# Fold products reordered to alternate between the two head halves, with separate even and odd fold semaphores

A Trainium2 kernel in raw Bass, reviewed for correctness before it was run.

## The reference

~~~python
import numpy as np
import jax
import jax.numpy as jnp
def _softmax(x, axis=-1):
    return jax.nn.softmax(x, axis=axis)
def _gelu(x):
    return jax.nn.gelu(x, approximate=True)
def _silu(x):
    return jax.nn.silu(x)
def _sigmoid(x):
    return jax.nn.sigmoid(x)
def _layernorm(x, axis=-1, eps=1e-05):
    m = jnp.mean(x, axis=axis, keepdims=True)
    v = jnp.var(x, axis=axis, keepdims=True)
    return (x - m) / jnp.sqrt(v + eps)
def _scatter_add(tgt, idx, src, axis=0):
    return tgt.at[idx].add(src)
def _segment_sum(src, seg, n):
    return jax.ops.segment_sum(src, seg, n)
kernel_name = 'mk_xattn_ffn_d1_seqx_r4_242909'
def setup_inputs(seed: int=0):
    np.random.seed(seed)
    _w = jnp.asarray
    def _rec_inputs():
        import jax
        import jax.numpy as jnp
        _rk = jax.random.key(seed)
        x = 7.22e-05 + 1 * jax.random.normal(jax.random.fold_in(_rk, 1), (4, 1024, 256), jnp.float32)
        _lenS = 1024 - jax.random.randint(jax.random.fold_in(_rk, 7), (4,), 0, max(1, 1024 // 4) + 1, jnp.int32)
        _lenS2 = 77 - jax.random.randint(jax.random.fold_in(_rk, 8), (4,), 0, max(1, 77 // 4) + 1, jnp.int32)
        _ctx_1024P = jax.random.normal(jax.random.fold_in(_rk, 11), (4, 16, 256), jnp.float32)
        _ctx_1024c = jax.random.dirichlet(jax.random.fold_in(_rk, 511), 0.3 * jnp.ones((16,), jnp.float32), (4, 77))
        _ctx_1024t = jnp.einsum('bsk,bkd->bsd', _ctx_1024c, _ctx_1024P)
        _ctx_1024t = _ctx_1024t * jax.lax.rsqrt(jnp.mean(jnp.square(_ctx_1024t)) + 1e-12) * 0.953939
        ctx_1024 = 4.13588e-05 + 0.999923 * (_ctx_1024t + 0.3 * jax.random.normal(jax.random.fold_in(_rk, 611), (4, 77, 256), jnp.float32))
        fside_1x16xSxS2_0 = 8.74812e-05 + 1.00005 * jax.random.normal(jax.random.fold_in(_rk, 12), (1, 16, 1024, 77), jnp.float32)
        _validS = jnp.arange(1024)[None, :] < _lenS[:, None]
        _validS2 = jnp.arange(77)[None, :] < _lenS2[:, None]
        _causal = jnp.tril(jnp.ones((1024, 1024), dtype=bool))
        mask_Bx1x1xS2_ff0 = jnp.where(jnp.ones((4, 1, 1, 77), dtype=bool), 0.0, -1000000000.0).astype(jnp.float32)
        return (x, ctx_1024, fside_1x16xSxS2_0, mask_Bx1x1xS2_ff0)
    x, ctx_1024, fside_1x16xSxS2_0, mask_Bx1x1xS2_ff0 = _rec_inputs()
    def _L0_xattn_setup():
        import jax, jax.numpy as jnp
        import numpy as np
        HIDDEN = 256
        NUM_HEADS = 16
        HEAD_DIM = 64
        key = jax.random.key(seed)
        ks = jax.random.split(key, 8)
        B, Sq, Skv = (4, 512, 512)
        scale = 1.0 / np.sqrt(HIDDEN)
        inp = {'q_hidden_states': jax.random.normal(ks[0], (B, Sq, HIDDEN), jnp.float32), 'kv_hidden_states': jax.random.normal(ks[1], (B, Skv, HIDDEN), jnp.float32), 'attention_bias': jax.random.normal(ks[2], (1, NUM_HEADS, Sq, Skv), jnp.float32), 'attention_mask': jnp.zeros((B, 1, 1, Skv), jnp.float32), 'Wq': jax.random.normal(ks[3], (HIDDEN, NUM_HEADS * HEAD_DIM), jnp.float32) * scale, 'Wk': jax.random.normal(ks[4], (HIDDEN, NUM_HEADS * HEAD_DIM), jnp.float32) * scale, 'Wv': jax.random.normal(ks[5], (HIDDEN, NUM_HEADS * HEAD_DIM), jnp.float32) * scale, 'Wo': jax.random.normal(ks[6], (NUM_HEADS * HEAD_DIM, HIDDEN), jnp.float32) * scale}
        return inp
    _L0_xattn_all = _L0_xattn_setup()
    _L0_xattn_in = {k: v for k, v in _L0_xattn_all.items() if k in ('Wq', 'Wk', 'Wv', 'Wo')}
    del _L0_xattn_all
    def _L0_ffn_setup():
        import jax, jax.numpy as jnp
        import numpy as np
        import math
        BETA = 0.9
        THRESHOLD = 1.0
        NUM_STEPS = 5
        ALPHA = 2.0
        @jax.custom_vjp
        def spike_fn(u):
            return (u > 0).astype(u.dtype)
        def _spike_fwd(u):
            return (spike_fn(u), u)
        def _spike_bwd(u, g):
            s = jnp.pi / 2.0 * ALPHA * u
            return (g * (ALPHA / 2.0) / (1.0 + s * s),)
        spike_fn.defvjp(_spike_fwd, _spike_bwd)
        key = jax.random.key(seed)
        k1, k2, k3 = jax.random.split(key, 3)
        n_embd = 256
        x = jax.random.normal(k1, (4, 512, n_embd), dtype=jnp.float32)
        W_fc = jax.random.normal(k2, (4 * n_embd, n_embd), dtype=jnp.float32) / math.sqrt(n_embd)
        W_proj = jax.random.normal(k3, (n_embd, 4 * n_embd), dtype=jnp.float32) / math.sqrt(4 * n_embd)
        return {'x': x, 'W_fc': W_fc, 'W_proj': W_proj}
    _L0_ffn_all = _L0_ffn_setup()
    _L0_ffn_in = {k: v for k, v in _L0_ffn_all.items() if k in ('W_fc', 'W_proj')}
    del _L0_ffn_all
    return {'x': x, 'ctx_1024': ctx_1024, 'fside_1x16xSxS2_0': fside_1x16xSxS2_0, 'mask_Bx1x1xS2_ff0': mask_Bx1x1xS2_ff0, 'L0_xattn_Wq': _L0_xattn_in['Wq'], 'L0_xattn_Wk': _L0_xattn_in['Wk'], 'L0_xattn_Wv': _L0_xattn_in['Wv'], 'L0_xattn_Wo': _L0_xattn_in['Wo'], 'L0_ffn_W_fc': _L0_ffn_in['W_fc'], 'L0_ffn_W_proj': _L0_ffn_in['W_proj']}
def reference(x, ctx_1024, fside_1x16xSxS2_0, mask_Bx1x1xS2_ff0, L0_xattn_Wq, L0_xattn_Wk, L0_xattn_Wv, L0_xattn_Wo, L0_ffn_W_fc, L0_ffn_W_proj):
    import jax
    import jax.numpy as jnp
    def _L0_xattn_ref(q_hidden_states, kv_hidden_states, attention_bias, attention_mask, Wq, Wk, Wv, Wo):
        import jax, jax.numpy as jnp
        import numpy as np
        HIDDEN = 256
        NUM_HEADS = 16
        HEAD_DIM = 64
        B, Sq, D = q_hidden_states.shape
        Skv = kv_hidden_states.shape[1]
        H, Dh = (NUM_HEADS, HEAD_DIM)
        q = (q_hidden_states @ Wq).reshape(B, Sq, H, Dh)
        k = (kv_hidden_states @ Wk).reshape(B, Skv, H, Dh)
        v = (kv_hidden_states @ Wv).reshape(B, Skv, H, Dh)
        bias = attention_bias + attention_mask
        scores = jnp.einsum('bqhd,bkhd->bhqk', q, k) + bias
        probs = jax.nn.softmax(scores, axis=-1)
        attn = jnp.einsum('bhqk,bkhd->bqhd', probs, v)
        attn = attn.reshape(B, Sq, H * Dh)
        return attn @ Wo
    def _L0_ffn_ref(x, W_fc, W_proj):
        import jax, jax.numpy as jnp
        import numpy as np
        import math
        BETA = 0.9
        THRESHOLD = 1.0
        NUM_STEPS = 5
        ALPHA = 2.0
        @jax.custom_vjp
        def spike_fn(u):
            return (u > 0).astype(u.dtype)
        def _spike_fwd(u):
            return (spike_fn(u), u)
        def _spike_bwd(u, g):
            s = jnp.pi / 2.0 * ALPHA * u
            return (g * (ALPHA / 2.0) / (1.0 + s * s),)
        spike_fn.defvjp(_spike_fwd, _spike_bwd)
        h = jnp.square(jax.nn.relu(jnp.einsum('bsd,fd->bsf', x, W_fc)))
        y = jnp.einsum('bsf,df->bsd', h, W_proj)
        def step(mem, _):
            reset = jax.lax.stop_gradient(spike_fn(mem - THRESHOLD))
            mem_new = BETA * mem + y - reset * THRESHOLD
            spk = spike_fn(mem_new - THRESHOLD)
            return (mem_new, spk)
        mem0 = jnp.zeros_like(y)
        _, spks = jax.lax.scan(step, mem0, None, length=NUM_STEPS)
        return jnp.sum(spks, axis=0) / NUM_STEPS
    x = x + _L0_xattn_ref(_layernorm(x, axis=-1), ctx_1024, fside_1x16xSxS2_0, mask_Bx1x1xS2_ff0, L0_xattn_Wq, L0_xattn_Wk, L0_xattn_Wv, L0_xattn_Wo)
    x = x + _L0_ffn_ref(_layernorm(x, axis=-1), L0_ffn_W_fc, L0_ffn_W_proj)
    return x
_drawn_inputs = setup_inputs
def setup_inputs(seed=0):
    import zlib
    import numpy as np
    out = dict(_drawn_inputs(seed))
    spreads = {}
    factors = {}
    for name, (base, spread) in spreads.items():
        noise = np.random.default_rng([zlib.crc32(name.encode()), seed]).standard_normal(out[name].shape)
        drawn = base * np.exp(spread * noise) if base else spread * noise
        out[name] = jnp.asarray(drawn.astype(out[name].dtype))
    for name, factor in factors.items():
        out[name] = (out[name] * factor).astype(out[name].dtype)
    return out
~~~

## The kernel before

This version passed the check below.

Parts that the change does not touch are left out, as marked.

~~~python
from contextlib import ExitStack
import numpy as np
import concourse.bass as bass
from concourse import mybir
ALU = mybir.AluOpType
ACT = mybir.ActivationFunctionType
F32 = mybir.dt.float32
F32R = mybir.dt.float32r
AX_X = mybir.AxisListType.X
P = 128
B, SEQ, D = 4, 1024, 256
H, DH, KV = 16, 64, 77
F = 1024
HK = H * KV
DC = D // P
FC = F // P
PAIRS = B // 2 * SEQ // P
HALF = PAIRS // 2
HP = H * DH // P
CHUNKS = -(-HK // P)
LAST = HK - (CHUNKS - 1) * P
BANK = 512
EPS = 1e-5
BETA, THRESHOLD, NUM_STEPS = 0.9, 1.0, 5
SCORE_COLS = [(c, min(c + BANK, HK)) for c in range(0, HK, BANK)]
CHUNK_GROUPS = [range(c, min(c + 4, CHUNKS)) for c in range(0, CHUNKS, 4)]
PER_BANK = BANK // (2 * KV)
HEAD_GROUPS = [range(i, min(i + PER_BANK, HP)) for i in range(0, HP, PER_BANK)]
FOLD_STEPS = [(c, r, heads) for c in range(DC) for r in range(2) for heads in HEAD_GROUPS]
WK_HALVES = [slice(0, HP // 2 * P), slice(HP // 2 * P, HP * P)]
FOLDS, PER_CHUNK = len(FOLD_STEPS), len(FOLD_STEPS) // DC
PASSES = [(0, 0), (0, 1), (1, 0)]
def spike_count(y):
    one, beta = np.float32(THRESHOLD), np.float32(BETA)
    mem, count = np.float32(0), 0
    for _ in range(NUM_STEPS):
        reset = np.float32(mem - one > 0)
        mem = beta * mem + y - reset * one
        count += int(mem - one > 0)
    return count
def spike_thresholds():
    found = []
    for count in range(1, NUM_STEPS + 1):
        below, above = (int(np.float32(v).view(np.int32)) for v in (0.125, 2.0))
        while above - below > 1:
            middle = (below + above) // 2
            if spike_count(np.int32(middle).view(np.float32)) >= count:
                above = middle
            else:
                below = middle
        found.append(float(np.int32(below).view(np.float32)))
    return found
def build(nc, x, ctxT, bias, mask, wqT, wk, wv, wo, wfcT, wpT, out):
    theta = spike_thresholds()
    with ExitStack() as ctx:
        def sb(name, shape, dt=F32):
            return ctx.enter_context(nc.sbuf_tensor(name, shape, dt))
        def psum(name, cols):
            return ctx.enter_context(nc.psum_tensor(name, [P, cols], F32))
        def sem(name):
            return ctx.enter_context(nc.semaphore(name))
# ... lines 62 to 64 left out
        wait_slot = sb("wait_slot", [P, 1])
        a_hl = sb("a_hl", [P, 2, 2, DC, HK], F32R)
        vw_hl = sb("vw_hl", [P, 2, 2, CHUNKS, D], F32R)
        wfc_hl = sb("wfc_hl", [P, 2, DC, F], F32R)
        wp_hl = sb("wp_hl", [P, 2, FC, D], F32R)
        wqT_sb = sb("wqT_sb", [P, HP, D])
        wo_sb = sb("wo_sb", [P, HP, D])
        kT1 = sb("kT1", [P, HP, 2 * KV])
        vT1 = sb("vT1", [P, HP, 2 * KV])
        bias_sb = sb("bias_sb", [P, HK])
        mask_sb = sb("mask_sb", [P, B, KV])
        x_in = sb("x_in", [P, 2, D])
        s_ab = [sb("s_a", [P, HK]), sb("s_b", [P, HK])]
        xn = sb("xn", [P, 2, D])
        xT_hl = sb("xT_hl", [P, 2, DC, 2 * P], F32R)
        head_max = sb("head_max", [P, 2, H])
        head_sum = sb("head_sum", [P, 2, H])
# ... lines 82 to 86 left out
        with ExitStack() as early:
            def tmp(name, shape):
                return early.enter_context(nc.sbuf_tensor(name, shape, F32))
            wkv_sb = tmp("wkv_sb", [P, 2, DC, H * DH])
            ctxT_sb = tmp("ctxT_sb", [P, DC, B * KV])
            kT0 = tmp("kT0", [P, HP, 2 * KV])
            vT0 = tmp("vT0", [P, HP, 2 * KV])
            wfc_raw = tmp("wfc_raw", [P, DC, F])
            wp_raw = tmp("wp_raw", [P, FC, D])
        pT_hl = sb("pT_hl", [P, 2, CHUNKS * P], F32R)
        hT_hl = sb("hT_hl", [P, 2, FC, 2 * P], F32R)
        x2T_hl = sb("x2T_hl", [P, 2, DC, 2 * P], F32R)
        relu_sb = sb("relu_sb", [P, 2, BANK])
        x_res = sb("x_res", [P, 2, D])
        x1 = sb("x1", [P, 2, D])
        x1_old = sb("x1_old", [P, 2, D])
        spikes = sb("spikes", [P, 2, D])
        kT, vT = [kT0, kT1], [vT0, vT1]
        vw_stage = wkv_sb[:, :, :, :].rearrange("p w c n -> p (w c n)")[:, 0:2 * HK]
        ps_fold = psum("ps_fold", 4 * BANK)
        ps_s, ps_x = ps_fold[:, 0:3 * BANK], ps_fold[:, 3 * BANK:4 * BANK]
        ps_t = [psum("ps_t0", BANK), psum("ps_t1", BANK)]
        ps_o = psum("ps_o", BANK)
        ps_y = psum("ps_y", BANK)
        v_banks = [ps_t[0][:, :], ps_t[1][:, :], ps_o[:, :], ps_y[:, :]]
        k_banks = [ps_s[:, 0:BANK], ps_s[:, BANK:2 * BANK], ps_s[:, 2 * BANK:3 * BANK]] + v_banks + [ps_x[:, :]]
        ctx_loaded, wv_loaded = sem("ctx_loaded"), sem("wv_loaded")
        wk_loaded = [sem("wk_loaded_0"), sem("wk_loaded_1")]
        wqT_loaded, wo_loaded, mask_loaded = sem("wqT_loaded"), sem("wo_loaded"), sem("mask_loaded")
        wfc_loaded, wp_loaded = sem("wfc_loaded"), sem("wp_loaded")
        blank_ready, ident_ready, power_ready = sem("blank_ready"), sem("ident_ready"), sem("power_ready")
        kv_psum = sem("kv_psum")
        kv_even = sem("kv_even")
        kv_odd = sem("kv_odd")
        fold_psum = sem("fold_psum")
        a_hi_done = sem("a_hi_done")
        a_split = sem("a_split")
        vw_even = sem("vw_even")
        vw_odd = sem("vw_odd")
        vw_psum = sem("vw_psum")
        vw_hi_done = sem("vw_hi_done")
        vw_split = sem("vw_split")
        w_hi_done = sem("w_hi_done")
        w_split = sem("w_split")
        x_loaded, bias_loaded, res_loaded = sem("x_loaded"), sem("bias_loaded"), sem("res_loaded")
        out_stored = sem("out_stored")
        ln_step = [sem("ln_step_x"), sem("ln_step_x1")]
        ln_var = [sem("ln_var_x"), sem("ln_var_x1")]
        ln_eps = [sem("ln_eps_x"), sem("ln_eps_x1")]
        ln_scale = [sem("ln_scale_x"), sem("ln_scale_x1")]
        xn_ready, x2n_ready = sem("xn_ready"), sem("x2n_ready")
        xT_psum, x2T_psum = sem("xT_psum"), sem("x2T_psum")
        xT_hi, x2T_hi = sem("xT_hi"), sem("x2T_hi")
        xT_split, x2T_split = sem("xT_split"), sem("x2T_split")
        scores_psum = sem("scores_psum")
        masked = sem("masked")
        biased = sem("biased")
        max_ready = sem("max_ready")
        shifted = sem("shifted")
        exp_done = sem("exp_done")
        sum_ready = sem("sum_ready")
        inv_ready = sem("inv_ready")
        probs_ready = sem("probs_ready")
        pT_psum = sem("pT_psum")
        pT_hi = sem("pT_hi")
        pT_split = sem("pT_split")
        attn_psum = sem("attn_psum")
# ... lines 154 to 167 left out
        def f32(ap):
            return ap.bitcast(F32)
        def fold_bank(n):
            return ps_fold[:, n % 4 * BANK:n % 4 * BANK + BANK]
        def in_bank(n):
            heads = FOLD_STEPS[n][2]
            return fold_bank(n)[:, 0:len(heads) * 2 * KV].rearrange("p (i b k) -> p b i k", b=2, k=KV)
        def in_heads(ap, n):
            _, r, heads = FOLD_STEPS[n]
            return ap.rearrange("p b (i r k) -> p r b i k", r=2, k=KV)[:, r, :, heads.start:heads.stop, :]
        def chunks(bank, group):
            return bank[:, 0:len(group) * P].rearrange("p (n q) -> p n q", q=P)
        def per_head(ap):
            return ap.rearrange("p (h k) -> p h k", k=KV)
        def stages(j):
            if not isinstance(j, int):
                return True, True, True, True
            return j < PAIRS, 0 <= j - 1 < PAIRS, 0 <= j - 2 < PAIRS, 0 <= j - 3 < PAIRS
        def waits_for_x1(j):
# ... lines 187 to 190 left out
        def _(sp):
            sp.dma_start(x_in[:, :, :], x[0]).then_inc(x_loaded, 16)
            sp.dma_start(ctxT_sb[:, :, :], ctxT.rearrange("(c p) n -> p c n", p=P)).then_inc(ctx_loaded, 16)
            for loaded, cols in zip(wk_loaded, WK_HALVES):
                sp.dma_start(wkv_sb[:, 0, :, cols], wk[:, cols].rearrange("(c p) n -> p c n", p=P))\
                    .then_inc(loaded, 16)
            sp.dma_start(wqT_sb[:, :, :], wqT.rearrange("(c p) n -> p c n", p=P)).then_inc(wqT_loaded, 16)
            sp.dma_start(mask_sb[:, :, :], mask.partition_broadcast(P)).then_inc(mask_loaded, 16)
            sp.dma_start(bias_sb[:, :], bias[0]).then_inc(bias_loaded, 16)
            sp.dma_start(wkv_sb[:, 1, :, :], wv.rearrange("(c p) n -> p c n", p=P)).then_inc(wv_loaded, 16)
            sp.dma_start(wo_sb[:, :, :], wo.rearrange("(c p) n -> p c n", p=P)).then_inc(wo_loaded, 16)
            sp.dma_start(wfc_raw[:, :, :], wfcT.rearrange("(c p) n -> p c n", p=P)).then_inc(wfc_loaded, 16)
            sp.dma_start(wp_raw[:, :, :], wpT.rearrange("(c p) n -> p c n", p=P)).then_inc(wp_loaded, 16)
# ... lines 204 to 230 left out
            step(3, 3)
            with sp.Fori(4, HALF) as j:
                step(j, j)
            step(HALF, 0)
            with sp.Fori(HALF + 1, PAIRS - 1) as j:
                step(j, j - HALF)
            step(PAIRS - 1, HALF - 1)
            step(PAIRS, None)
            step(PAIRS + 1, None)
            step(PAIRS + 2, None)
            sp.wait_ge(out_stored, 16 * PAIRS)
        @block.tensor
        def _(pe):
            def product(dst, lhs, rhs, first, last):
                for n, (i, k) in enumerate(PASSES):
                    ins = nc.tensor.matmul(dst, lhs(i), rhs(k), start=first and n == 0,
                                           stop=last and n == len(PASSES) - 1)
                return ins
            def key_values(w, banks, first, blocks):
                for n in blocks:
                    if w == 0 and n in (0, HP // 2):
                        pe.wait_ge(wk_loaded[n // (HP // 2)], 16)
                    if n >= len(banks):
                        before = first + n - len(banks)
                        pe.wait_ge(kv_odd if before % 2 else kv_even, before // 2 + 1)
                    elif w == 0 and n == HP - 1:
                        pe.wait_ge(xT_split, 1)
                    for c in range(DC):
                        ins = nc.tensor.matmul(banks[n % len(banks)][:, 0:B * KV], wkv_sb[:, w, c, n * P:n * P + P],
                                               ctxT_sb[:, c, :], start=c == 0, stop=c == DC - 1)
                    ins.then_inc(kv_psum, 1)
            def wait_key_values(n, first):
                if n < len(HEAD_GROUPS):
                    blocks = first + HEAD_GROUPS[n].stop
                    pe.wait_ge(kv_even, (blocks + 1) // 2)
                    pe.wait_ge(kv_odd, blocks // 2)
            def fold_product(n, left, right):
                c, r, heads = FOLD_STEPS[n]
                rows = slice(r * DH, r * DH + DH)
                for i, pair in enumerate(heads):
                    ins = nc.tensor.matmul(fold_bank(n)[:, i * 2 * KV:(i + 1) * 2 * KV],
                                           left[rows, pair, c * P:c * P + P], right[rows, pair, :],
                                           start=True, stop=True)
                ins.then_inc(fold_psum, 1)
            def fold_a(s):
                if s == 0:
                    pe.wait_ge(wqT_loaded, 16)
                else:
                    pe.wait_ge(biased, 2 * HALF)
                    pe.wait_ge(xT_split, HALF + 1)
                for n in range(FOLDS):
                    if s == 0:
                        wait_key_values(n, 0)
                    if n >= 4:
                        pe.wait_ge(a_split, s * FOLDS + n - 3)
                    fold_product(n, wqT_sb, kT[s])
            def turn_vw(s, dc):
                staged = (s * FOLDS + (dc + 1) * PER_CHUNK) // 2
                pe.wait_ge(vw_even, staged)
                pe.wait_ge(vw_odd, staged)
                for b in range(2):
                    for g, group in enumerate(CHUNK_GROUPS):
                        n = len(CHUNK_GROUPS) * ((2 * s + dc) * 2 + b) + g
                        wait(pe, vw_split, n - 2)
                        for c in group:
                            w = P if c < CHUNKS - 1 else LAST
                            at = b * HK + c * P
                            ins = nc.tensor.transpose(v_banks[g][0:w, c % 4 * P:c % 4 * P + P],
                                                      vw_stage[:, at:at + w], ident[:, :])
                        ins.then_inc(vw_psum, 1)
            def fold_vw(s):
                if s == 0:
                    pe.wait_ge(wo_loaded, 16)
                def products(steps):
                    for n in steps:
                        if s == 0:
                            wait_key_values(n, HP)
                        if n == 0:
                            pe.wait_ge(biased, 2 * s * HALF + 2)
                        elif n == 3:
                            pe.wait_ge(xT_split, s * HALF + 2)
                        elif n >= 4:
                            pe.wait_ge(vw_odd if n % 2 else vw_even, (s * FOLDS + n - 4) // 2 + 1)
                        fold_product(n, wo_sb, vT[s])
                products(range(PER_CHUNK + 4))
                if s == 1:
                    pe.wait_ge(relu_done, 4 * (HALF - 1))
                    pe.wait_ge(pT_split, 6 * HALF)
                    pe.wait_ge(x1_ready, 2 * HALF)
                turn_vw(s, 0)
                products(range(PER_CHUNK + 4, FOLDS))
                pe.wait_ge(vw_even, (s * FOLDS + 8) // 2 + 1)
                scores(s * HALF + 1, 0, 0)
                turn_vw(s, 1)
                scores(s * HALF + 1, 0, 1)
                scores(s * HALF + 1, 0, 2)
            def turn_x(dst_ready):
                for c in range(DC):
                    for t in range(2):
                        at = c * 2 * P + t * P
                        ins = nc.tensor.transpose(ps_x[:, at:at + P], xn[:, t, c * P:c * P + P], ident[:, :])
                ins.then_inc(dst_ready, 1)
            def turn_x_in(j):
                pe.wait_ge(xn_ready, j + 1)
                if isinstance(j, int) and j == 0:
                    pe.wait_ge(ident_ready, 1)
                if not isinstance(j, int) or j >= 3:
                    pe.wait_ge(x2T_split, j - 2)
                elif j:
                    pe.wait_ge(xT_split, j)
                turn_x(xT_psum)
            def turn_x1(m):
                pe.wait_ge(x2n_ready, m + 1)
                if isinstance(m, int):
                    pe.wait_ge(xT_split, min(m + 3, PAIRS))
                else:
                    pe.wait_ge(xT_split, m + 3)
                turn_x(x2T_psum)
            def scores(j, t, n):
                if n == 0:
                    pe.wait_ge(xT_split, j + 1)
                    wait(pe, biased, 2 * j + t)
                lo, hi = SCORE_COLS[n]
                for c in range(DC):
                    ins = product(ps_s[:, lo:hi], lambda i: xT_hl[:, i, c, t * P:t * P + P],
                                  lambda k: a_hl[:, k, t, c, lo:hi], c == 0, c == DC - 1)
                if n == len(SCORE_COLS) - 1:
                    ins.then_inc(scores_psum, 1)
            def turn_probs(p, t, g, bank):
                if g == 0:
                    pe.wait_ge(probs_ready, 2 * p + t + 1)
                for c in CHUNK_GROUPS[g]:
                    w = P if c < CHUNKS - 1 else LAST
                    ins = nc.tensor.transpose(ps_t[bank][0:w, c % 4 * P:c % 4 * P + P],
                                              s_ab[t][:, c * P:c * P + w], ident[:, :])
                ins.then_inc(pT_psum, 1)
            def values(p, t):
                wait(pe, x1_ready, 2 * p + t)
                for g, group in enumerate(CHUNK_GROUPS):
                    pe.wait_ge(pT_split, 6 * p + 3 * t + g + 1)
                    for c in group:
                        k = P if c < CHUNKS - 1 else LAST
                        ins = product(ps_o[:, t * D:t * D + D], lambda i: pT_hl[0:k, i, c * P:c * P + P],
                                      lambda i: vw_hl[0:k, i, t, c, :], c == 0, c == CHUNKS - 1)
                ins.then_inc(attn_psum, 1)
            def ffn_up(m, u, bank):
                if u == 0:
# ... lines 378 to 380 left out
                for f in (2 * u, 2 * u + 1):
                    for c in range(DC):
                        ins = product(ps_t[bank][:, f % 2 * 2 * P:f % 2 * 2 * P + 2 * P],
                                      lambda i: wfc_hl[:, i, c, f * P:f * P + P],
                                      lambda k: x2T_hl[:, k, c, :], c == 0, c == DC - 1)
                ins.then_inc(h_psum, 1)
            def ffn_down(m):
                wait(pe, out_ready, m)
                for t in range(2):
                    for f in range(FC):
                        if t == 0 and f % 2 == 0:
                            pe.wait_ge(h_split, 4 * m + f // 2 + 1)
                        ins = product(ps_y[:, t * D:t * D + D], lambda i: hT_hl[:, i, f, t * P:t * P + P],
                                      lambda k: wp_hl[:, k, f, :], f == 0, f == FC - 1)
                ins.then_inc(y_psum, 1)
            def step(j):
                score, value, ffn, _ = stages(j)
# ... lines 398 to 400 left out
                if value:
                    if follows_fold(j):
                        pe.wait_ge(vw_split, 4 * len(CHUNK_GROUPS) * (p // HALF + 1))
                    if not isinstance(j, int) or m > 0:
                        wait(pe, relu_done, 4 * m)
# ... lines 406 to 418 left out
                if ffn:
                    if value:
                        pe.wait_ge(pT_split, 6 * p + 2)
                    else:
                        pe.wait_ge(relu_done, 4 * m)
                    ffn_up(m, 0, 1)
# ... lines 425 to 447 left out
                if ffn:
                    if value:
                        pe.wait_ge(pT_split, 6 * p + 5)
                    else:
                        pe.wait_ge(relu_done, 4 * m + 2)
                    ffn_up(m, 2, 0)
                if not isinstance(j, int) or j + 1 < PAIRS:
                    turn_x_in(j + 1)
                if ffn:
                    if value:
                        pe.wait_ge(pT_split, 6 * p + 6)
                    else:
                        pe.wait_ge(relu_done, 4 * m + 1)
                    ffn_up(m, 3, 1)
# ... lines 462 to 465 left out
            def step_1():
                pe.wait_ge(vw_split, 4 * len(CHUNK_GROUPS))
                turn_probs(0, 0, 0, 0)
                turn_probs(0, 0, 1, 1)
# ... lines 470 to 481 left out
            def loops():
# ... lines 483 to 487 left out
                fold_a(1)
                pe.wait_ge(a_split, 2 * FOLDS)
                step(HALF)
                fold_vw(1)
                step(HALF + 1)
                with pe.Fori(HALF + 2, PAIRS - 1) as j:
                    step(j)
                step(PAIRS - 1)
                step(PAIRS)
                step(PAIRS + 1)
            turn_x_in(0)
            pe.wait_ge(ctx_loaded, 16)
            key_values(0, k_banks, 0, range(HP))
            fold_a(0)
            pe.wait_ge(wv_loaded, 16)
            key_values(1, v_banks, HP, range(0, 2))
            pe.wait_ge(a_split, FOLDS)
            for n in range(len(SCORE_COLS)):
                scores(0, 0, n)
            key_values(1, v_banks, HP, range(2, 4))
            for n in range(len(SCORE_COLS)):
                scores(0, 1, n)
            turn_x_in(1)
            key_values(1, v_banks, HP, range(4, HP))
            fold_vw(0)
            loops()
        @block.scalar
        def _(act):
            def copy(dst, src):
                return nc.scalar.activation(dst, src, ACT.Copy)
            def fold_a(s):
                if s == 1:
                    act.wait_ge(scores_psum, 2 * HALF)
                for n, (c, _, _) in enumerate(FOLD_STEPS):
                    act.wait_ge(fold_psum, 2 * s * FOLDS + n + 1)
                    copy(in_heads(a_hl[:, 0, :, c, :], n), in_bank(n)).then_inc(a_hi_done, 1)
            def fold_vw(s):
                if s == 0:
                    act.wait_ge(kv_psum, 2 * HP)
                else:
                    act.wait_ge(attn_psum, 2 * HALF)
                for dc in range(DC):
                    for n in range(dc * PER_CHUNK, (dc + 1) * PER_CHUNK, 2):
                        act.wait_ge(fold_psum, (2 * s + 1) * FOLDS + n + 1)
                        copy(in_heads(vw_stage.rearrange("p (b n) -> p b n", b=2), n), in_bank(n))\
                            .then_inc(vw_even, 1)
                    for b in range(2):
                        for g, group in enumerate(CHUNK_GROUPS):
                            act.wait_ge(vw_psum, len(CHUNK_GROUPS) * ((2 * s + dc) * 2 + b) + g + 1)
                            copy(vw_hl[:, 0, b, group.start:group.stop, dc * P:dc * P + P],
                                 chunks(v_banks[g], group)).then_inc(vw_hi_done, 1)
            def turn_hi(dst, wait_psum, count, done):
                act.wait_ge(wait_psum, count)
                copy(dst, ps_x[:, :].rearrange("p (c q) -> p c q", c=DC)).then_inc(done, 1)
            def x_hi(j):
                wait(act, scores_psum, 2 * j)
                turn_hi(xT_hl[:, 0, :, :], xT_psum, j + 1, xT_hi)
            def x1_hi(m):
                wait(act, h_psum, 4 * m)
                turn_hi(x2T_hl[:, 0, :, :], x2T_psum, m + 1, x2T_hi)
            def probs_hi(p, t, g, bank):
                n = 6 * p + 3 * t + g
                if g == 0:
                    wait(act, attn_psum, 2 * p + t)
                act.wait_ge(pT_psum, n + 1)
                w = len(CHUNK_GROUPS[g]) * P
                copy(pT_hl[:, 0, g * BANK:g * BANK + w], ps_t[bank][:, 0:w]).then_inc(pT_hi, 1)
            def keep_x1(m):
                act.wait_ge(x1_ready, 2 * m + 2)
                wait(act, out_ready, m)
                copy(x1_old[:, :, :], x1[:, :, :]).then_inc(x1_copied, 1)
            def exponent(j, t):
                act.wait_ge(shifted, 2 * j + t + 1)
                nc.scalar.activation(s_ab[t][:, :], s_ab[t][:, :], ACT.Exp).then_inc(exp_done, 1)
            def relu(m, u, bank):
                n = 4 * m + u
                wait(act, h_split, 4 * m + max(u - 1, 0))
                act.wait_ge(h_psum, n + 1)
                nc.scalar.activation(relu_sb[:, u % 2, :], ps_t[bank][:, :], ACT.Relu).then_inc(relu_done, 1)
            def hidden_hi(m, u):
                act.wait_ge(relu_done, 4 * m + u + 1)
                r = relu_sb[:, u % 2, :]
                nc.scalar.activation(r, r, ACT.Square).then_inc(squared, 1)
                wait(act, y_psum, m)
                act.wait_ge(squared, 4 * m + u + 1)
                copy(hT_hl[:, 0, 2 * u:2 * u + 2, :],
                     relu_sb[:, u % 2, :].rearrange("p (f q) -> p f q", f=2)).then_inc(h_hi, 1)
            def step(j):
# ... lines 576 to 608 left out
                if score:
                    exponent(j, 1)
            def keys_values(out, banks, first, blocks):
                for n in blocks:
                    act.wait_ge(kv_psum, first + n + 1)
                    for s in range(2):
                        ins = copy(out[s][:, n, :], banks[n % len(banks)][:, s * 2 * KV:(s + 1) * 2 * KV])
                    ins.then_inc(kv_odd, 1)
            x_hi(0)
            keys_values(kT, k_banks, 0, range(1, HP, 2))
            fold_a(0)
            keys_values(vT, v_banks, HP, range(1, 2))
            act.wait_ge(wfc_loaded, 16)
            copy(wfc_hl[:, 0, :, :], wfc_raw[:, :, :]).then_inc(w_hi_done, 1)
            keys_values(vT, v_banks, HP, range(3, 4))
            act.wait_ge(wp_loaded, 16)
            copy(wp_hl[:, 0, :, :], wp_raw[:, :, :]).then_inc(w_hi_done, 1)
            x_hi(1)
            keys_values(vT, v_banks, HP, range(5, HP, 2))
            exponent(0, 0)
            fold_vw(0)
            exponent(0, 1)
            act.wait_ge(w_split, 2)
            step(1)
            step(2)
            step(3)
            with act.Fori(4, HALF) as j:
                step(j)
            fold_a(1)
            step(HALF)
            fold_vw(1)
            with act.Fori(HALF + 1, PAIRS - 1) as j:
                step(j)
            step(PAIRS - 1)
            step(PAIRS)
            step(PAIRS + 1)
        @block.vector
        def _(dve):
            def subtract(dst, a, b):
                return nc.vector.tensor_tensor(dst, a, b, ALU.subtract)
            def fold_a(s):
                for n, (c, _, _) in enumerate(FOLD_STEPS):
                    dve.wait_ge(a_hi_done, s * FOLDS + n + 1)
                    subtract(in_heads(a_hl[:, 1, :, c, :], n), in_bank(n),
                             f32(in_heads(a_hl[:, 0, :, c, :], n))).then_inc(a_split, 1)
            def fold_vw(s):
                if s == 0:
                    dve.wait_ge(kv_psum, 2 * HP)
                else:
                    dve.wait_ge(attn_psum, 2 * HALF)
                for dc in range(DC):
                    for n in range(dc * PER_CHUNK + 1, (dc + 1) * PER_CHUNK, 2):
                        dve.wait_ge(fold_psum, (2 * s + 1) * FOLDS + n + 1)
                        nc.vector.tensor_copy(in_heads(vw_stage.rearrange("p (b n) -> p b n", b=2), n), in_bank(n))\
                            .then_inc(vw_odd, 1)
                    for b in range(2):
                        for g, group in enumerate(CHUNK_GROUPS):
                            dve.wait_ge(vw_hi_done, len(CHUNK_GROUPS) * ((2 * s + dc) * 2 + b) + g + 1)
                            at = (b, slice(group.start, group.stop), slice(dc * P, dc * P + P))
                            subtract(vw_hl[:, 1, *at], chunks(v_banks[g], group), f32(vw_hl[:, 0, *at]))\
                                .then_inc(vw_split, 1)
            def turn_lo(hl, hi_done, count, done):
                dve.wait_ge(hi_done, count)
                subtract(hl[:, 1, :, :], ps_x[:, :].rearrange("p (c q) -> p c q", c=DC),
                         f32(hl[:, 0, :, :])).then_inc(done, 1)
            def layer_stats(which, src, j):
                for t in range(2):
                    ins = nc.vector.bn_stats(ln_stats[:, which, t, :], src[:, t, :])
                    ins.then_inc(ln_step[which], 1)
                dve.wait_ge(ln_step[which], 2 * j + 2)
                nc.vector.memset(wait_slot[:, :], 0.0)
                for t in range(2):
                    ins = nc.vector.bn_aggr(ln_mv[:, which, t, :], ln_stats[:, which, t, :])
                ins.then_inc(ln_var[which], 1)
            def layer_apply(which, src, j, done):
                dve.wait_ge(ln_scale[which], j + 1)
                dve.wait_ge(ln_var[which], j + 1)
                for t in range(2):
                    ins = nc.vector.tensor_scalar(xn[:, t, :], src[:, t, :], ln_mv[:, which, t, 0:1],
                                                  ln_rstd[:, which, t:t + 1], ALU.subtract, ALU.mult)
                ins.then_inc(done, 1)
            def x_stats(j):
                dve.wait_ge(x_loaded, 16 * (j + 1))
                layer_stats(0, x_in, j)
            def x_apply(j):
                if not isinstance(j, int) or j >= 3:
                    dve.wait_ge(x2T_psum, j - 2)
                elif j:
                    dve.wait_ge(xT_psum, j)
                layer_apply(0, x_in, j, xn_ready)
# ... lines 699 to 701 left out
            def x1_apply(p):
                if isinstance(p, int):
                    dve.wait_ge(xT_psum, min(p + 3, PAIRS))
                else:
                    dve.wait_ge(xT_psum, p + 3)
                layer_apply(1, x1, p, x2n_ready)
# ... lines 708 to 721 left out
            def probs_lo(p, t, g, bank):
                dve.wait_ge(pT_hi, 6 * p + 3 * t + g + 1)
                w = len(CHUNK_GROUPS[g]) * P
                at = slice(g * BANK, g * BANK + w)
                subtract(pT_hl[:, 1, at], ps_t[bank][:, 0:w], f32(pT_hl[:, 0, at])).then_inc(pT_split, 1)
            def residual(p, t):
# ... lines 728 to 733 left out
            def hidden_lo(m, u):
                dve.wait_ge(h_hi, 4 * m + u + 1)
                subtract(hT_hl[:, 1, 2 * u:2 * u + 2, :], relu_sb[:, u % 2, :].rearrange("p (f q) -> p f q", f=2),
                         f32(hT_hl[:, 0, 2 * u:2 * u + 2, :])).then_inc(h_split, 1)
            def count_spikes(k, first, last):
                flat = spikes[:, :, :].rearrange("p t d -> p (t d)")
                if first == 0:
                    dve.wait_ge(y_psum, k + 1)
                    wait(dve, out_stored, 16 * k)
                    nc.vector.tensor_scalar(flat, ps_y[:, :], theta[0], None, ALU.is_gt).then_inc(spike_step, 1)
                for n in range(max(first, 1), last + 1):
                    dve.wait_ge(spike_step, NUM_STEPS * k + n)
                    nc.vector.scalar_tensor_tensor(out=flat, in0=ps_y[:, :], scalar=theta[n], in1=flat,
# ... lines 747 to 802 left out
            def step_1():
# ... lines 804 to 819 left out
                sums(1, 1)
            def keys_values(out, banks, first, blocks):
                for n in blocks:
                    dve.wait_ge(kv_psum, first + n + 1)
                    for s in range(2):
                        ins = nc.vector.tensor_copy(out[s][:, n, :],
                                                    banks[n % len(banks)][:, s * 2 * KV:(s + 1) * 2 * KV])
                    ins.then_inc(kv_even, 1)
            x_stats(0)
            x_apply(0)
            turn_lo(xT_hl, xT_hi, 1, xT_split)
            keys_values(kT, k_banks, 0, range(0, HP, 2))
            fold_a(0)
            keys_values(vT, v_banks, HP, range(0, 2, 2))
            x_stats(1)
            x_apply(1)
            add_bias(0, 0)
            keys_values(vT, v_banks, HP, range(2, 4, 2))
            add_bias(0, 1)
            turn_lo(xT_hl, xT_hi, 2, xT_split)
            keys_values(vT, v_banks, HP, range(4, HP, 2))
            sums(0, 0)
            fold_vw(0)
# ... lines 843 to 859 left out
        def _(pool):
            def spread(stat):
                return stat.unsqueeze(2).broadcast_to([P, H, KV])
            def add_mask(j, t, s):
                if t == 0:
# ... lines 865 to 867 left out
                if not isinstance(j, int) or j > 0:
                    pool.wait_ge(pT_psum, 6 * (j - 1) + 3 * t + 3)
                row = mask_sb[:, 2 * s + t, :].unsqueeze(1).broadcast_to([P, H, KV])
                nc.gpsimd.tensor_tensor(per_head(s_ab[t][:, :]), per_head(bias_sb[:, :]), row, ALU.add)\
                    .then_inc(masked, 1)
# ... lines 873 to 935 left out
def kernel(x, ctx_1024, fside_1x16xSxS2_0, mask_Bx1x1xS2_ff0, L0_xattn_Wq, L0_xattn_Wk, L0_xattn_Wv,
# ... lines 937 to 943 left out
    host = {
        "x": pairs(_np.asarray(x)),
        "ctxT": _np.asarray(ctx_1024).reshape(B * KV, D).T,
        "bias": _np.asarray(fside_1x16xSxS2_0)[0].transpose(1, 0, 2).reshape(SEQ // P, P, HK),
        "mask": _np.asarray(mask_Bx1x1xS2_ff0).reshape(B, KV),
        "wqT": _np.asarray(L0_xattn_Wq).T,
        "wk": _np.asarray(L0_xattn_Wk),
# ... lines 951 to 957 left out
    for name, a in host.items():
        arrays[f"in_{name}"] = _np.ascontiguousarray(a)
        args[name] = nc.dram_tensor(f"in_{name}", a.shape, _mybir.dt.from_np(a.dtype), kind="ExternalInput").ap()
    args["out"] = nc.dram_tensor("out_0", (PAIRS, P, 2, D), F32, kind="ExternalOutput").ap()
# ... lines 962 to 966 left out
~~~

## The change

The fold stage multiplies two 64-row head halves, and each matmul uses only half of the PE rows. The change orders `FOLD_STEPS` so that the two halves of one head group are neighbours, and issues their matmuls alternately into two PSUM banks so that the row tiles can overlap. The single `fold_psum` count is split into `fold_even` and `fold_odd`, since two steps now finish almost together. The waits for bank reuse and for keys and values are rewritten for steps taken two at a time.

~~~diff
--- before.py
+++ after.py
@@ -25,9 +25,9 @@
 SCORE_COLS = [(c, min(c + BANK, HK)) for c in range(0, HK, BANK)]
 CHUNK_GROUPS = [range(c, min(c + 4, CHUNKS)) for c in range(0, CHUNKS, 4)]
 PER_BANK = BANK // (2 * KV)
 HEAD_GROUPS = [range(i, min(i + PER_BANK, HP)) for i in range(0, HP, PER_BANK)]
-FOLD_STEPS = [(c, r, heads) for c in range(DC) for r in range(2) for heads in HEAD_GROUPS]
+FOLD_STEPS = [(c, r, heads) for c in range(DC) for heads in HEAD_GROUPS for r in range(2)]
 WK_HALVES = [slice(0, HP // 2 * P), slice(HP // 2 * P, HP * P)]
 FOLDS, PER_CHUNK = len(FOLD_STEPS), len(FOLD_STEPS) // DC
 PASSES = [(0, 0), (0, 1), (1, 0)]
 def spike_count(y):
@@ -117,9 +117,10 @@
         blank_ready, ident_ready, power_ready = sem("blank_ready"), sem("ident_ready"), sem("power_ready")
         kv_psum = sem("kv_psum")
         kv_even = sem("kv_even")
         kv_odd = sem("kv_odd")
-        fold_psum = sem("fold_psum")
+        fold_even = sem("fold_even")
+        fold_odd = sem("fold_odd")
         a_hi_done = sem("a_hi_done")
         a_split = sem("a_split")
         vw_even = sem("vw_even")
         vw_odd = sem("vw_odd")
@@ -259,32 +260,34 @@
                         ins = nc.tensor.matmul(banks[n % len(banks)][:, 0:B * KV], wkv_sb[:, w, c, n * P:n * P + P],
                                                ctxT_sb[:, c, :], start=c == 0, stop=c == DC - 1)
                     ins.then_inc(kv_psum, 1)
             def wait_key_values(n, first):
-                if n < len(HEAD_GROUPS):
-                    blocks = first + HEAD_GROUPS[n].stop
+                if n < 2 * len(HEAD_GROUPS):
+                    blocks = first + HEAD_GROUPS[n // 2].stop
                     pe.wait_ge(kv_even, (blocks + 1) // 2)
                     pe.wait_ge(kv_odd, blocks // 2)
-            def fold_product(n, left, right):
-                c, r, heads = FOLD_STEPS[n]
-                rows = slice(r * DH, r * DH + DH)
+            def fold_products(n, left, right):
+                c, _, heads = FOLD_STEPS[n]
                 for i, pair in enumerate(heads):
-                    ins = nc.tensor.matmul(fold_bank(n)[:, i * 2 * KV:(i + 1) * 2 * KV],
-                                           left[rows, pair, c * P:c * P + P], right[rows, pair, :],
-                                           start=True, stop=True)
-                ins.then_inc(fold_psum, 1)
+                    for r in range(2):
+                        rows = slice(r * DH, r * DH + DH)
+                        ins = nc.tensor.matmul(fold_bank(n + r)[:, i * 2 * KV:(i + 1) * 2 * KV],
+                                               left[rows, pair, c * P:c * P + P], right[rows, pair, :],
+                                               start=True, stop=True)
+                        if i == len(heads) - 1:
+                            ins.then_inc(fold_even if r == 0 else fold_odd, 1)
             def fold_a(s):
                 if s == 0:
                     pe.wait_ge(wqT_loaded, 16)
                 else:
                     pe.wait_ge(biased, 2 * HALF)
                     pe.wait_ge(xT_split, HALF + 1)
-                for n in range(FOLDS):
+                for n in range(0, FOLDS, 2):
                     if s == 0:
                         wait_key_values(n, 0)
                     if n >= 4:
-                        pe.wait_ge(a_split, s * FOLDS + n - 3)
-                    fold_product(n, wqT_sb, kT[s])
+                        pe.wait_ge(a_split, s * FOLDS + n - 2)
+                    fold_products(n, wqT_sb, kT[s])
             def turn_vw(s, dc):
                 staged = (s * FOLDS + (dc + 1) * PER_CHUNK) // 2
                 pe.wait_ge(vw_even, staged)
                 pe.wait_ge(vw_odd, staged)
@@ -306,20 +309,21 @@
                         if s == 0:
                             wait_key_values(n, HP)
                         if n == 0:
                             pe.wait_ge(biased, 2 * s * HALF + 2)
-                        elif n == 3:
+                        elif n == 2:
                             pe.wait_ge(xT_split, s * HALF + 2)
-                        elif n >= 4:
-                            pe.wait_ge(vw_odd if n % 2 else vw_even, (s * FOLDS + n - 4) // 2 + 1)
-                        fold_product(n, wo_sb, vT[s])
-                products(range(PER_CHUNK + 4))
+                        else:
+                            pe.wait_ge(vw_even, (s * FOLDS + n - 4) // 2 + 1)
+                            pe.wait_ge(vw_odd, (s * FOLDS + n - 4) // 2 + 1)
+                        fold_products(n, wo_sb, vT[s])
+                products(range(0, PER_CHUNK + 4, 2))
                 if s == 1:
                     pe.wait_ge(relu_done, 4 * (HALF - 1))
                     pe.wait_ge(pT_split, 6 * HALF)
                     pe.wait_ge(x1_ready, 2 * HALF)
                 turn_vw(s, 0)
-                products(range(PER_CHUNK + 4, FOLDS))
+                products(range(PER_CHUNK + 4, FOLDS, 2))
                 pe.wait_ge(vw_even, (s * FOLDS + 8) // 2 + 1)
                 scores(s * HALF + 1, 0, 0)
                 turn_vw(s, 1)
                 scores(s * HALF + 1, 0, 1)
@@ -518,18 +522,18 @@
             def fold_a(s):
                 if s == 1:
                     act.wait_ge(scores_psum, 2 * HALF)
                 for n, (c, _, _) in enumerate(FOLD_STEPS):
-                    act.wait_ge(fold_psum, 2 * s * FOLDS + n + 1)
+                    act.wait_ge(fold_odd if n % 2 else fold_even, s * FOLDS + n // 2 + 1)
                     copy(in_heads(a_hl[:, 0, :, c, :], n), in_bank(n)).then_inc(a_hi_done, 1)
             def fold_vw(s):
                 if s == 0:
                     act.wait_ge(kv_psum, 2 * HP)
                 else:
                     act.wait_ge(attn_psum, 2 * HALF)
                 for dc in range(DC):
                     for n in range(dc * PER_CHUNK, (dc + 1) * PER_CHUNK, 2):
-                        act.wait_ge(fold_psum, (2 * s + 1) * FOLDS + n + 1)
+                        act.wait_ge(fold_even, (2 * s + 1) * FOLDS // 2 + n // 2 + 1)
                         copy(in_heads(vw_stage.rearrange("p (b n) -> p b n", b=2), n), in_bank(n))\
                             .then_inc(vw_even, 1)
                     for b in range(2):
                         for g, group in enumerate(CHUNK_GROUPS):
@@ -657,9 +661,9 @@
                 else:
                     dve.wait_ge(attn_psum, 2 * HALF)
                 for dc in range(DC):
                     for n in range(dc * PER_CHUNK + 1, (dc + 1) * PER_CHUNK, 2):
-                        dve.wait_ge(fold_psum, (2 * s + 1) * FOLDS + n + 1)
+                        dve.wait_ge(fold_odd, (2 * s + 1) * FOLDS // 2 + n // 2 + 1)
                         nc.vector.tensor_copy(in_heads(vw_stage.rearrange("p (b n) -> p b n", b=2), n), in_bank(n))\
                             .then_inc(vw_odd, 1)
                     for b in range(2):
                         for g, group in enumerate(CHUNK_GROUPS):
~~~

## The check

The check is the build for the chip, then a run in the instruction-level simulator with its race detector on. The run must end, and the outputs must be finite and agree with the reference within bounds. The ways it can end:

A. it passes
B. a data race: two accesses to the same memory (SBUF, PSUM or DRAM) that nothing orders, a PSUM bank conflict among them
C. a semaphore race: a wait that different increments can meet, or an increment or clear that is not ordered with a wait and can change what the wait sees
D. deadlock or hang: instructions wait on each other for ever, whether the build finds the cycle, the simulator stops, or the run times out
E. NaN or inf turns up in an output or on the way
F. wrong values: finite, but they differ from the reference by more than the check allows
G. a read of memory that was never written or still holds another tile's data, or an access out of bounds
H. the build refuses the kernel: no space, an operand or instruction that the hardware rules do not allow, or a check of the builder such as low-precision accumulation
I. the chip stops the program with an error

## The review, before the run

Constants: HP = 8, PER_BANK = 3, HEAD_GROUPS = [0,3), [3,6), [6,8), FOLDS = 12, PER_CHUNK = 6. Step n uses bank n % 4 of `ps_fold`, and bank 3 is `ps_x`. Even steps are now r = 0 and odd steps r = 1.

**First use of the four banks in `fold_a(0)` (least trust).** The key projection leaves its blocks in `k_banks`: blocks 0, 1, 2 in `ps_s`, blocks 3 to 6 in `v_banks`, and block 7 in `ps_x`. ACT evacuates the odd blocks 1, 3, 5, 7, each adding one to `kv_odd`. So block 7 is read out only when `kv_odd` reaches 4.

- n = 0: `blocks = first + HEAD_GROUPS[n // 2].stop` gives 3, so `kv_even >= 2` and `kv_odd >= 1`. Steps 0 and 1 write banks 0 and 1, whose blocks 0 and 1 are out. Safe.
- n = 2: blocks = 6, so `kv_even >= 3` and `kv_odd >= 3`. Steps 2 and 3 write banks 2 and 3. Bank 2 held block 2, which is out. Bank 3 held block 7, and `kv_odd >= 3` covers only blocks 1, 3 and 5.
- n = 4: blocks = 8 gives `kv_odd >= 4`, one pair too late.

In the old order, step 2 used HEAD_GROUPS[2] and waited for all eight blocks before step 3 touched bank 3. That protection was implicit, and the new pairing loses it.

A search for another edge finds none. The `a_split` wait begins at n = 4. `xT_split >= 1` before block 7 concerns the earlier x transpose in the same bank. `wqT_loaded` is a DMA. `kv_even` comes from DVE and says nothing of ACT's fourth copy.

So the matmul into `fold_bank(3)[:, 0:154]` and its successors are unordered against ACT's copies of `banks[7][:, 0:154]` and `[:, 154:308]`. They share partitions and columns. The Trainium skill's PSUM page counts a TensorE write against a ScalarE read in one bank and quadrant as a collision.

The products of steps 0 and 1 probably give ACT time to finish, so the numbers may come out right. No semaphore guarantees it.

**Semaphore counts.** Each fold adds 6 to each of `fold_even` and `fold_odd`. `fold_a(s)` starts from s * 12, and `fold_vw(s)` from (2s + 1) * 12 // 2 = 6 or 18. Both match the order a0, v0, a1, v1. PE is the only incrementer of either.

**Bank reuse in `fold_a`.** `a_split >= s * FOLDS + n - 2` at n = 4 requires steps 0 and 1 to be split, which frees banks 0 and 1. Correct for later pairs too.

**Bank reuse in `fold_vw`.** At n = 4 both `vw_even` and `vw_odd` need 6s + 1, which covers steps 0 and 1. `xT_split` is waited for at n = 2, before step 3 writes bank 3. Value blocks use `v_banks`, which excludes `ps_x`, so the hazard above does not recur. `biased` covers the score banks.

**Progress.** Steps 0 to 9 precede `turn_vw(s, 0)`. At n = 8 the waits need three even and three odd evacuations, all of chunk 0. Steps 10 and 11 wait for steps 6 and 7, which are evacuated after the first turn. No cycle.

**`vw_even` before `scores(..., 0, 0)`.** Value 6s + 5 covers step 8, the last user of bank 0. Banks 1 and 2 follow `turn_vw(s, 1)`, which waits for every evacuation.

**Row tiles.** The skill's TensorE page lets distinct row groups overlap, and its PSUM page forbids different row tiles in one bank at once. The two halves always use neighbouring banks, so this holds.

**Layout and numerics.** `in_heads` and `in_bank` take r and heads from the same `FOLD_STEPS` entry as n. The products use `fold_bank(n + r)`, and entry n + r has that r. Every matmul is a complete group with `start=True, stop=True`. Coverage of `a_hl` and `vw_stage` is unchanged.

Chances: A 6%, B 87%, C 2%, D 1%, E 0.5%, F 2%, G 0.5%, H 0.5%, I 0.5%.

Forecast: B.

## The result

The version failed with a data race.

~~~text
PsumBankConflict: PSUM bank conflict (core 0): Activation READ(ps_fold) and the earlier PE WRITE(ps_fold) both use PSUM bank 3, partitions 0-31, and nothing orders them: the earlier instruction is PE instruction #30 and engine Activation is only synchronized with PE instructions through #20. Two engines may not access one 2048-byte PSUM bank within the same 32-partition quadrant at the same time, reads included and whether or not their bytes overlap (here partitions 0-127 on PE and 0-127 on Activation): the bank is one single-ported RAM per partition and the hardware does not arbitrate. On trn2 the NEFF runs to completion and NRT reports TRAINIUM_NC_ERROR_TYPE_PSUM_COLLISION (NRT_EXEC_COMPLETED_WITH_ERR, code 1004), a colliding read can return corrupted data and a colliding Activation or DVE write is mostly dropped; measured for every pairing of a PE write, an Activation read or write and a DVE read or write in one block, clean across quadrants and across banks. Order the two with a semaphore wait, or put them on different banks. (neuron-cc's scheduler fences such pairs, in a pass concourse does not run; Tile serializes the accesses to each PSUM bank.)
Prior Instruction I-238 :  PE Matmult out=[dt.float32@ps_fold_set+1690:[[2048, 128], [1, 154]]] in=[dt.float32@kT0_set+79464:[[1232, 64], [1, 154]], dt.float32@wqT_sb_set+132096:[[2048, 64], [1, 128]]] start_tensor_calc=True stop_tensor_calc=True tile_size=(64, 128) tile_position=(64, 0) 
Current Instruction I-2919 : ACT Activation wait:S[kv_psum]>=8 out=[dt.float32@kT0_set+1078:[[1232, 128], [1, 154]]] in=[dt.float32@ps_fold_set+1536:[[2048, 128], [1, 154]], 0, 1, 0] func=ActivationFunctionType.Copy 
~~~

## The repair

A later version passed the same check. Against the failing version:

~~~diff
--- before.py
+++ after.py
@@ -103,19 +103,21 @@
         spikes = sb("spikes", [P, 2, D])
         kT, vT = [kT0, kT1], [vT0, vT1]
         vw_stage = wkv_sb[:, :, :, :].rearrange("p w c n -> p (w c n)")[:, 0:2 * HK]
         ps_fold = psum("ps_fold", 4 * BANK)
         ps_s, ps_x = ps_fold[:, 0:3 * BANK], ps_fold[:, 3 * BANK:4 * BANK]
         ps_t = [psum("ps_t0", BANK), psum("ps_t1", BANK)]
         ps_o = psum("ps_o", BANK)
         ps_y = psum("ps_y", BANK)
         v_banks = [ps_t[0][:, :], ps_t[1][:, :], ps_o[:, :], ps_y[:, :]]
-        k_banks = [ps_s[:, 0:BANK], ps_s[:, BANK:2 * BANK], ps_s[:, 2 * BANK:3 * BANK]] + v_banks + [ps_x[:, :]]
+        k_banks = [ps_s[:, 0:BANK], ps_s[:, BANK:2 * BANK], ps_s[:, 2 * BANK:3 * BANK]] + v_banks
+        x_block = HEAD_GROUPS[1].stop - 1
+        k_banks.insert(x_block, ps_x[:, :])
         ctx_loaded, wv_loaded = sem("ctx_loaded"), sem("wv_loaded")
         wk_loaded = [sem("wk_loaded_0"), sem("wk_loaded_1")]
         wqT_loaded, wo_loaded, mask_loaded = sem("wqT_loaded"), sem("wo_loaded"), sem("mask_loaded")
         wfc_loaded, wp_loaded = sem("wfc_loaded"), sem("wp_loaded")
         blank_ready, ident_ready, power_ready = sem("blank_ready"), sem("ident_ready"), sem("power_ready")
         kv_psum = sem("kv_psum")
         kv_even = sem("kv_even")
         kv_odd = sem("kv_odd")
         fold_even = sem("fold_even")
@@ -248,19 +250,19 @@
                                            stop=last and n == len(PASSES) - 1)
                 return ins
             def key_values(w, banks, first, blocks):
                 for n in blocks:
                     if w == 0 and n in (0, HP // 2):
                         pe.wait_ge(wk_loaded[n // (HP // 2)], 16)
                     if n >= len(banks):
                         before = first + n - len(banks)
                         pe.wait_ge(kv_odd if before % 2 else kv_even, before // 2 + 1)
-                    elif w == 0 and n == HP - 1:
+                    elif w == 0 and n == x_block:
                         pe.wait_ge(xT_split, 1)
                     for c in range(DC):
                         ins = nc.tensor.matmul(banks[n % len(banks)][:, 0:B * KV], wkv_sb[:, w, c, n * P:n * P + P],
                                                ctxT_sb[:, c, :], start=c == 0, stop=c == DC - 1)
                     ins.then_inc(kv_psum, 1)
             def wait_key_values(n, first):
                 if n < 2 * len(HEAD_GROUPS):
                     blocks = first + HEAD_GROUPS[n // 2].stop
                     pe.wait_ge(kv_even, (blocks + 1) // 2)
~~~

## Which parts matter

Each of these was run through the same check:

- only the part of the repair at lines 112 to 112 (from `k_banks = [ps_s[:, 0:BANK], ps_s[:, BANK:2 * BANK], ps_s[:, 2 * BANK:3`) of the failing version: failed with a data race ("PsumBankConflict: PSUM bank conflict (core 0): PE WRITE(ps_fold) and the earlier Activation READ(ps_fold) both use PSUM bank 3, partitions 0-31, and nothing orders them: the earlier instruction is Activation instruction #1 and engine PE is only synchronized with Activation instructions through #0. Two engines may not access one 2048-byte PSUM bank within the same 32-partition quadrant at the same time, reads included and whether or not their bytes overlap (here partitions 0-127 on Activation and 0-127 on PE): the bank is one single-ported RAM per partiti")

## Why

**The fault.** Two lines combine. The new `FOLD_STEPS` order puts both halves of one head group in adjacent steps. The wait `blocks = first + HEAD_GROUPS[n // 2].stop` then asks only for the key blocks up to the last one which that pair of steps reads. It does not ask whether the banks which the pair writes have been emptied.

`k_banks` placed key block 7 last, in `ps_x`, which is bank 3 of `ps_fold`. ACT copies the odd blocks 1, 3, 5, 7, and `kv_odd` rises by one after each, so block 7 is out only at `kv_odd` = 4.

At n = 2 the second head group ends at 6, so PE waits for `kv_even >= 3` and `kv_odd >= 3`. It then issues steps 2 and 3, and step 3 writes `fold_bank(3)`. Nothing orders those matmuls against ACT's copies of block 7.

In the old order, step 2 was the third head group with r = 0. Its wait had `stop` = 8, hence `kv_odd >= 4`, and it came before step 3 touched bank 3. That wait was there for the operands and protected the bank by accident.

**The message, counted out.** PE issues 4 transposes in `turn_x_in(0)` and 16 key matmuls, which makes #20. That is as far as ACT is synchronised, through `S[kv_psum]>=8`. Steps 0 and 1 are #21 to #26. The pair at n = 2 starts with #27, so #30 is its second head pair with r = 1.

The operands agree. `ps_fold_set+1690` is 3 * 512 + 154, the second slot of bank 3, and `tile_position=(64, 0)` is r = 1. The offsets into `kT0` and `wqT_sb` both come to pair 4. On the ACT side, `kT0_set+1078` is 7 * 154, block 7, read from offset 1536, the start of bank 3.

**The repair.** `x_block` is 6 - 1 = 5, and `k_banks.insert(x_block, ps_x[:, :])` moves block 5 into `ps_x`. Blocks 6 and 7 move to `ps_o` and `ps_y`. The existing `kv_odd >= 3` at n = 2 now means that block 5 has been read out, so bank 3 is free before step 3. This is a real order by semaphore, so it cures the race.

The second hunk moves `pe.wait_ge(xT_split, 1)` from block 7 to `x_block`. It is needed because `ps_x` first holds the transposed x of trip 0, which ACT and DVE still have to read. The run with only the `k_banks` part shows this: PE's write to bank 3 conflicts with "Activation instruction #1". That fits the copy in `x_hi(0)`, the first ACT instruction in the printed order. The two hunks belong together. The second hunk alone is not run, and it would name an `x_block` that is not defined.

The later reuse of `ps_o` and `ps_y` by value blocks 2 and 3 is safe, since the n = 4 wait covers all eight key blocks.

**Not involved.** `fold_even`, `fold_odd`, their waits in ACT and DVE, and the `a_split`, `vw_even` and `vw_odd` waits are the same in the passing version. `wait_key_values` is also unchanged there. A wait for `kv_odd >= 4` at n = 2 should order the pair as well, at the price of holding PE longer; not run.

**Not settled.** The run gives the conflict and no output values, so whether the failing version's numbers would have been wrong is not shown.

## On a chip

Yes, it would do harm when the two accesses overlap: the Trainium skill's PSUM page says that a TensorE write against a ScalarE read in one bank and quadrant is not arbitrated, ends with status 1004 and mostly gives the reader wrong data. By the code, even without overlap in time, the first two step 3 matmuls, if they land first, overwrite columns 0 to 307 of bank 3, where key block 7 is held, and ACT would copy fold products into `kT`. Neither was run on a chip.

## The review in hindsight

The review was right, and the deciding step was the count at n = 2: "Bank 3 held block 7, and `kv_odd >= 3` covers only blocks 1, 3 and 5." It also saw that the old step 2 had waited for all eight blocks, and it looked through the other semaphores for a substitute edge before concluding that none existed.

One remark was weak: "The products of steps 0 and 1 probably give ACT time to finish". PE is held at n = 2 until `kv_odd` reaches 3, which is ACT finishing block 5, and the next copy in ACT's order is block 7. If that wait is what holds PE, steps 2 and 3 start together with the copy of block 7. The message agrees: it names PE #30 as the earlier instruction and the first copy of block 7 as the current one.

## What to carry to other kernels

When steps are reordered or paired, check each wait for two duties: that the operands are ready, and that the bank about to be written has been emptied. A wait written for the first may have covered the second only through the old order, so list what each bank last held and the semaphore value at which its reader is done. When a buffer moves to another bank, move the wait for that bank's earlier user with it; the run of the first half of this repair alone failed on exactly that.
